# A change to a kernel

A Trainium2 kernel in raw Bass. Each change is traced through the code before it is run; then its result is given, and at the end why.

## The inputs

The reference program's inputs, by name, type and shape:

~~~text
x: float32 [6250, 512]
src: int32 [100000]
dst: int32 [100000]
L0_gnn_W: float32 [512, 512]
L0_gnn_b: float32 [512]
L0_mix_w_qkv: float32 [512, 1536]
L0_mix_w_out: float32 [512, 512]
L0_mix_b_out: float32 [512]
L0_ffn_router_w: float32 [512, 8]
L0_ffn_w1: float32 [8, 512, 256]
L0_ffn_b1: float32 [8, 256]
L0_ffn_w2: float32 [8, 256, 512]
L0_ffn_b2: float32 [8, 512]
L0_ffn_gamma: float32 [8, 512]
L0_ffn_beta: float32 [8, 512]
~~~

## The kernel

This version passes the check below. Parts that the changes do not touch are left out, as marked.

~~~python
from contextlib import ExitStack
import concourse.bass as bass
from concourse import mybir
FP32 = mybir.dt.float32
FP32R = mybir.dt.float32r
BF16 = mybir.dt.bfloat16
I32 = mybir.dt.int32
U32 = mybir.dt.uint32
ALU = mybir.AluOpType
ACT = mybir.ActivationFunctionType
P = 128
N = 6250
D = 512
E = 100000
C = D // P
HEAD = 64
HEADS = D // HEAD
NX = 8
# ... lines 19 to 23 left out
NT = 50
REAL = -(-N // P)
LAST = N - (REAL - 1) * P
WINDOWS = REAL
PAIR = 2 * P
BLOCKS = -(-E // PAIR)
BG = -(-BLOCKS // P)
STEPS = 8
TURNS = -(-(BLOCKS + WINDOWS - 1) // STEPS)
T = TURNS * STEPS
SLOTS = 2 * STEPS
SPLIT = (0, 1, 3, 4, 5, 7)
TILE_SPLIT = len(SPLIT) // 2
MB = 106
# ... lines 38 to 61 left out
        self.eng, self.sem, self.n = eng, sem, 0
# ... lines 63 to 65 left out
    def add(self, ins):
        ins.then_inc(self.sem, 1)
        self.n = self.n + 1
# ... lines 69 to 76 left out
def tile_of(x, t):
    return x[:, bass.ds(t, 1), :].rearrange("p a n -> p (a n)")
def flat(v):
    return v.rearrange("p a b -> p (a b)")
def build(nc, x, src, dst, gW, gb, wqkv, wout, bout, rw, w1, b1, w2, b2, gamma, beta, out):
    with ExitStack() as ctx:
        uid = [0]
        retired = []
        def stage(run, words, *args):
            own = []
            def sem(name):
                uid[0] += 1
                own.append(nc.alloc_semaphore(name=f"{name}_{uid[0]}"))
                return own[-1]
            uid[0] += 1
            with nc.sbuf_tensor(f"scratch_{uid[0]}", [P, words], FP32) as scratch:
                run(nc, sem, d, k, X, Mem(scratch, words), *args)
            for s in retired:
                nc.release_semaphore(s)
            retired[:] = own
            if run is not combine:
                for s in own:
                    nc.gpsimd.sem_clear(s)
        def dram(name, shape, dt=FP32):
            return nc.dram_tensor(name, shape, dt, kind="Internal").ap()
        d = dict(
# ... lines 103 to 107 left out
            xs=dram("xs_scratch", (MB * P, D)),
            ys=dram("ys_scratch", (MB * P, D)),
        )
        big = ctx.enter_context(nc.sbuf_tensor("big", [P, NT * D], FP32))
        X = big[:, :].rearrange("p (t n) -> p t n", n=D)
        KEPT, LATE = 3912, 1264
        keep = Mem(ctx.enter_context(nc.sbuf_tensor("kept", [P, KEPT], FP32)), KEPT)
        k = dict(
            ident=keep.take(P), tri=keep.take(P), ones=keep.take(P), bd=keep.take(P), iota=keep.take(P),
            pidx=keep.take(1), eps=keep.take(1), epsm=keep.take(1), epsz=keep.take(1),
            rowmask=keep.take(NT), stats=keep.take(NT, 6), rstd=keep.take(NT), nmr=keep.take(NT),
            sdeg=keep.take(NT), dinv=keep.take(NT), small=keep.take(8, NT),
# ... lines 120 to 126 stand in the diff
            M1=late.take(NT, NX), M2=late.take(NT, NX), v12=late.take(NT, 2),
            pos=late.take(2, NT, dt=I32), gate=late.take(2, NT),
            expert=late.take(MB, dt=I32), wr=late.take(C, NX),
# ... lines 130 to 134 left out
def prepare(nc, sem, d, k, X, keep, banks, x, src, dst, gW, bout):
    W = keep.take(C, D)
    boutb = keep.take(D)
    xn = [keep.take(D) for _ in range(2)]
    xT = [keep.take(C, P) for _ in range(2)]
    xb = [keep.take(D) for _ in range(2)]
    nat_i = keep.take(BG, PAIR, dt=I32)
    nat_s = keep.take(BG, PAIR)
    nat_d = keep.take(BG, PAIR)
    dT = keep.take(2, BG * P, dt=I32)
    dT2 = keep.take(2, BG * P, dt=I32)
# ... lines 146 to 154 stand in the diff
    onehot = keep.take(BG, T)
    spread = keep.take(2, P)
# ... lines 157 to 164 stand in the diff
    s_iota, s_const = sem("iotas_made"), sem("constants_made")
    s_natd, s_dTp = sem("dst_converted"), sem("dst_transposed")
    s_var, s_sq, s_ln = sem("variances"), sem("std_done"), sem("ln_ready")
    s_xn, s_T, s_xT, s_h, s_hs = sem("xn_made"), sem("xn_transposed"), sem("xT_copied"), sem("h_made"), sem("h_kept")
    s_xb = sem("xb_made")
    s_xTst = [sem(f"xT_stored{u}") for u in range(2)]
# ... lines 171 to 256 stand in the diff
            nc.vector.memset(nat_i, -1).then_inc(s_edges0, 1)
            nc.vector.memset(nat_s.bitcast(I32), 0).then_inc(s_edges0, 1)
            nc.vector.memset(X[:, REAL - 1:NT, :], 0.0).then_inc(s_xz, 1)
            nc.vector.memset(zero, 0.0).then_inc(s_z, 1)
# ... lines 261 to 267 left out
            link(nc.vector.memset(k["bd"][0:HEAD, 0:HEAD], 1.0))
            link(nc.vector.memset(k["bd"][HEAD:P, HEAD:P], 1.0))
            dve.wait_ge(s_iota, 2)
# ... lines 271 to 277 stand in the diff
            dve.sem_inc(s_const, 1)
            dve.wait_ge(s_dst, 48)
            nc.vector.tensor_copy(flat(nat_d), flat(nat_i)).then_inc(s_natd, 1)
            dve.wait_ge(s_dTp, 1)
            for half in range(2):
                link.add(nc.vector.tensor_copy(dT[:, half, :], banks[5 + half][:, :]))
            link.wait()
            link(nc.vector.tensor_single_scalar(flat(dT2), flat(dT), P.bit_length() - 1, ALU.arith_shift_right))
# ... lines 286 to 331 stand in the diff
            pe.sem_inc(s_h, 2)
            pe.sem_inc(s_hs, 2)
            for u in range(2):
                pe.sem_inc(s_xTst[u], 16)
                pe.sem_inc(s_xbst[u], 16)
            pe.wait_ge(s_const, 1)
            pe.wait_ge(s_natd, 1)
            for half in range(2):
                for g in range(BG):
                    last = nc.tensor.transpose(banks[5 + half][:, g * P:(g + 1) * P], nat_d[:, g, half * P:(half + 1) * P], k["ident"])
# ... lines 342 to 366 stand in the diff
        mix_in(nc, sem, d, k, X, keep, Mem(tensor, words, FP32R), banks, wqkv, wout, gb)
def mix_in(nc, sem, d, k, X, keep, rounded, banks, wqkv, wout, gb):
    A = keep.take(2 * C, D)
# ... lines 370 to 375 left out
    xT = keep.take(2, D)
# ... lines 377 to 379 left out
    zero = keep.take(P)
    keep.at = kvm
# ... lines 382 to 397 left out
    s_xT = [sem(f"xT_loaded{u}") for u in range(2)]
    s_K, s_kr, s_k, s_V, s_v, s_kv = (sem(n) for n in ("k_made", "k_read", "k_ready", "v_made", "v_ready", "kv_summed"))
    s_z, s_z1, s_rz = sem("zeros_ready"), sem("norm_read"), sem("norm_inverted")
    s_Z = sem("inverses_spread")
    s_bd, s_Mp, s_M = sem("kv_blocks_ready"), sem("m_made"), sem("m_kept")
    s_xp, s_xb = sem("xT_pair_loaded"), [sem(f"xb_loaded{u}") for u in range(2)]
# ... lines 404 to 410 left out
    with nc.Block() as block:
# ... lines 412 to 443 left out
        def _(pool):
            with pool.Fori(0, TURNS) as i:
                for slot in range(SLOTS):
                    if slot % STEPS == 0:
                        pool.wait_ge(s_idx, 2 * i + slot // STEPS + 1)
                    pool.wait_ge(s_agg, STEPS * i + slot // 2 + 1)
                    pool.sem_inc(s_pc, 1)
                    pool.indirect_dma_start(G[:, slot, :], None, d["h"],
                                            bass.IndirectOffsetOnAxis(ap=idx[:, slot:slot + 1], axis=0)).then_inc(s_g[slot], 16)
# ... lines 453 to 498 left out
                nc.vector.tensor_scalar(idx[:, half * STEPS:(half + 1) * STEPS], k["edge_src"][:, cols], 0.0, None, ALU.add).then_inc(s_idx, 1)
# ... lines 500 to 515 left out
            link(nc.vector.tensor_scalar(sel[:, C - 1, :], k["iota"][0:HEADS, :], float(HEAD), None, ALU.is_ge))
            for c in range(C):
                link(nc.vector.tensor_scalar(sel[:, c, :], sel[:, C - 1, :], 2.0 * c, k["pidx"][0:HEADS, :], ALU.add, ALU.is_equal))
# ... lines 519 to 536 left out
                            nc.vector.scalar_tensor_tensor(tile_of(X, t), gbb, k["sdeg"][:, bass.ds(t, 1)], tile_of(X, t), ALU.mult, ALU.add).then_inc(s_bg, 1)
# ... lines 538 to 584 left out
        def _(pe):
# ... lines 586 to 681 left out
                    for c in range(C):
                        last = nc.tensor.matmul(psO[u][:, :], eq[c // 2][:, c % 2, u * P:(u + 1) * P], M[:, c, :], start=c == 0, stop=c == C - 1)
                    last.then_inc(s_O, 1)
# ... lines 685 to 770 stand in the diff
    xm = [keep.take(D) for _ in range(V)]
    x2 = [keep.take(D) for _ in range(2)]
    xT = [keep.take(C, P) for _ in range(2)]
# ... lines 774 to 777 left out
    S = k["small"]
    psT, psL = banks[0:2], banks[2:4]
    s_w = sem("router_loaded")
    s_xm = [sem(f"xm_loaded{v}") for v in range(V)]
    s_g, s_x1, s_st, s_x1st = sem("gcn_ready"), sem("x1_made"), sem("stats_made"), sem("x1_stored")
    s_var, s_sq, s_ln = sem("variances"), sem("std_done"), sem("ln_ready")
    s_x2, s_T, s_xT, s_L, s_lg = (sem(n) for n in ("x2_made", "x2_transposed", "xT_copied", "logits_made", "logits_kept"))
    s_norm, s_gate, s_e = sem("x_normed"), sem("gate_gaps"), sem("gate_exps")
    s_c, s_ac, s_vc, s_vo = sem("vector_chain"), sem("act_ordered"), sem("choice_chain"), sem("vector_ordered")
    with nc.Block() as block:
        @block.sync
        def _(sp):
            for v in range(V):
                sp.dma_start(xm[v], d["xm"][v * P:(v + 1) * P, :]).then_inc(s_xm[v], 16)
            sp.dma_start(k["wr"], rw.rearrange("(c p) e -> p c e", p=P)).then_inc(s_w, 16)
            def store(t):
                sp.dma_start(d["x1"][bass.ds(t * P, P), :], tile_of(X, t)).then_inc(s_x1st, 16)
            with sp.Fori(0, NT // V - 1) as i:
                for v in range(V):
                    sp.wait_ge(s_x1, V * i + v + 1)
                    store(V * i + v)
                    sp.dma_start(xm[v], d["xm"][bass.ds((V * i + V + v) * P, P), :]).then_inc(s_xm[v], 16)
            for v in range(V):
                sp.wait_ge(s_x1, NT - V + v + 1)
                store(NT - V + v)
            sp.wait_ge(s_x1st, 16 * NT)
# ... lines 804 to 810 left out
                    nc.scalar.activation(g[v], tile_of(X, t), ACT.Relu, scale=k["dinv"][:, bass.ds(t, 1)]).then_inc(s_g, 1)
# ... lines 812 to 819 left out
                    nc.scalar.activation(x2[u], tile_of(X, t), ACT.Identity, bias=k["nmr"][:, bass.ds(t, 1)], scale=k["rstd"][:, bass.ds(t, 1)]).then_inc(s_x2, 1)
# ... lines 821 to 839 left out
                    nc.vector.bn_stats(k["stats"][:, bass.ds(t, 1), :].rearrange("p a s -> p (a s)"), tile_of(X, t)).then_inc(s_st, 1)
# ... lines 841 to 852 left out
                    nc.vector.tensor_scalar(tile_of(X, t), tile_of(X, t), k["rstd"][:, bass.ds(t, 1)], k["nmr"][:, bass.ds(t, 1)], ALU.mult, ALU.add).then_inc(s_norm, 1)
# ... lines 854 to 877 left out
                        then(nc.vector.tensor_scalar(M[:, bass.ds(t, 1), :].rearrange("p a e -> p (a e)"), k["iota"][:, 0:NX], ixf[u][:, m:m + 1],
                                                     k["rowmask"][:, bass.ds(t, 1)], ALU.is_equal, ALU.mult))
# ... lines 880 to 889 left out
        def _(pe):
            pe.sem_inc(s_T, 2)
            pe.sem_inc(s_L, 2)
            pe.sem_inc(s_lg, 2)
            pe.wait_ge(s_w, 16)
            with pe.Fori(0, NT // 2) as i:
                for u in range(2):
                    pe.wait_ge(s_x2, 2 * i + u + 1)
                    for c in range(C):
                        last = nc.tensor.transpose(psT[u][:, c * P:(c + 1) * P], x2[u][:, c * P:(c + 1) * P], k["ident"])
                    last.then_inc(s_T, 1)
                for u in range(2):
                    pe.wait_ge(s_xT, 2 * i + u + 1)
                    pe.wait_ge(s_lg, 2 * i + u + 1)
                    for c in range(C):
                        last = nc.tensor.matmul(psL[u][:, 0:NX], xT[u][:, c, :], k["wr"][:, c, :], start=c == 0, stop=c == C - 1)
                    last.then_inc(s_L, 1)
def dispatch(nc, sem, d, k, X, keep, banks):
# ... lines 908 to 911 left out
    slot = keep.take(2, NT)
    zeros = keep.take(NT)
    cnt, nb, binc, bexc, base = (keep.take(NX) for _ in range(5))
    ni = keep.take(2, NX, dt=I32)
    iota_i = keep.take(P, dt=I32)
    ex = keep.take(MB)
    s_c, s_both, s_ps, s_pos, s_out = sem("vector_chain"), sem("choices_ready"), sem("ranks_made"), sem("slots_ready"), sem("rows_sent")
    with nc.Block() as block:
        @block.vector
        def _(dve):
            link = Chain(dve, s_c)
            nc.vector.memset(zeros, 0.0)
            link(nc.vector.tensor_tensor(flat(both), flat(k["M1"]), flat(k["M2"]), ALU.add))
            dve.sem_inc(s_both, 1)
            dve.wait_ge(s_ps, 1)
            rank = banks[0][:, 0:NT * NX].rearrange("p (t e) -> p t e", e=NX)
            total = banks[1][:, 0:NT * NX].rearrange("p (t e) -> p t e", e=NX)
            for e in range(NX):
                link.add(nc.vector.tensor_tensor_scan(incl[:, :, e], total[:, :, e], zeros, 0.0, ALU.add, ALU.add))
            link.wait()
            link.add(nc.vector.tensor_tensor(pos, incl, rank, ALU.add))
            link(nc.vector.tensor_scalar(ni[:, 0, :], incl[:, NT - 1, :], float(P - 1), None, ALU.add))
            link.add(nc.vector.tensor_tensor(pos, pos, total, ALU.subtract))
            link(nc.vector.tensor_single_scalar(ni[:, 1, :], ni[:, 0, :], P.bit_length() - 1, ALU.arith_shift_right))
            link(nc.vector.tensor_copy(nb, ni[:, 1, :]))
            link(nc.vector.tensor_tensor_scan(binc, nb, zeros[:, 0:NX], 0.0, ALU.add, ALU.add))
            link(nc.vector.tensor_tensor(bexc, binc, nb, ALU.subtract))
            link(nc.vector.tensor_scalar(base, bexc, float(P), None, ALU.mult))
            link(nc.vector.tensor_tensor(pos, pos, base.unsqueeze(1).to_broadcast([P, NT, NX]), ALU.add))
            for m, M in enumerate((k["M1"], k["M2"])):
                link(nc.vector.tensor_tensor(pick[:, m], M, pos, ALU.mult))
# ... lines 943 to 945 left out
            link(nc.vector.tensor_scalar(ex, k["iota"][:, 0:MB], bexc[:, 1:2], None, ALU.is_ge))
            for e in range(2, NX):
                link(nc.vector.scalar_tensor_tensor(ex, k["iota"][:, 0:MB], bexc[:, e:e + 1], ex, ALU.is_ge, ALU.add))
            link(nc.vector.tensor_copy(k["expert"], ex))
        @block.tensor
        def _(pe):
            pe.wait_ge(s_both, 1)
            nc.tensor.matmul(banks[0][:, 0:NT * NX], k["tri"], flat(both), start=True, stop=True)
            nc.tensor.matmul(banks[1][:, 0:NT * NX], k["ones"], flat(both), start=True, stop=True).then_inc(s_ps, 1)
        @block.gpsimd
        def _(pool):
            pool.wait_ge(s_pos, 1)
            for t in range(REAL):
                rows = P if t < REAL - 1 else LAST
                for m in range(2):
                    pool.indirect_dma_start(d["xs"], bass.IndirectOffsetOnAxis(ap=k["pos"][0:rows, m, t:t + 1], axis=0), X[0:rows, t, :], None).then_inc(s_out, 16)
            pool.wait_ge(s_out, 32 * REAL)
def experts(nc, sem, d, k, X, keep, banks, w1, b1, w2, b2, gamma, beta):
# ... lines 964 to 967 left out
    xs = [m.take(D) for _ in range(4)]
    xb = [m.take(D) for _ in range(4)]
    xsT, hb, hT, r, n, g, y = ([m.take(w) for _ in range(2)] for w in (D, F, F, D, D, D, D))
    st, mv, sd, rs, nm = ([m.take(w) for _ in range(2)] for w in (6, 2, 1, 1, 1))
    psX, psH, psG, psY = banks[0:2], banks[2:4], banks[4:6], banks[6:8]
# ... lines 973 to 975 left out
    s_T, s_xT, s_H, s_hb, s_G, s_hT, s_Y = (sem(n) for n in ("x_transposed", "xT_copied", "h_made", "h_biased", "h_transposed", "hT_copied", "y_made"))
    s_xb, s_r, s_v, s_sd, s_y, s_pc = (sem(n) for n in ("x_biased", "r_made", "var_made", "std_made", "y_ready", "pool_ordered"))
    s_st, s_rs, s_nm, s_n, s_g, s_vo = (sem(n) for n in ("stats_made", "rstd_made", "mean_scaled", "normed", "gamma_applied", "vector_ordered"))
    def pipeline(eng, turn, ahead, behind):
        lo, hi = 4 * -(-behind // 4), (MB - ahead) // 4 * 4
# ... lines 981 to 989 left out
    with nc.Block() as block:
        @block.sync
        def _(sp):
            sp.dma_start(flat(b1b), b1.rearrange("(o e) n -> o (e n)", o=1).broadcast_to([P, NX * F])).then_inc(s_bb, 16)
# ... lines 994 to 1089 left out
                        last = nc.tensor.transpose(psX[v][:, c * P:(c + 1) * P], xs[j][:, c * P:(c + 1) * P], k["ident"])
# ... lines 1091 to 1102 left out
                        last = nc.tensor.transpose(psG[v][:, c * P:(c + 1) * P], hb[v][:, c * P:(c + 1) * P], k["ident"])
# ... lines 1104 to 1149 left out
        def _(pool):
            for t in range(REAL):
                r = t % R
                if t >= R:
                    pool.wait_ge(s_o, t - R + 1)
                rows = P if t < REAL - 1 else LAST
                for j, (y, s) in enumerate(((y1, s_y1), (y2, s_y2))):
                    pool.indirect_dma_start(y[r][0:rows, :], None, d["ys"], bass.IndirectOffsetOnAxis(ap=k["pos"][0:rows, j, t:t + 1], axis=0)).then_inc(s[r], 16)
        @block.vector
        def _(dve):
            def tile(t, i, r, rows):
                dve.wait_ge(s_x1[r], 16 * i + 16)
                dve.wait_ge(s_y1[r], 16 * i + 16)
                nc.vector.scalar_tensor_tensor(o1[r][0:rows, :], y1[r][0:rows, :], k["gate"][0:rows, 0, bass.ds(t, 1)], x1[r][0:rows, :], ALU.mult, ALU.add).then_inc(s_o1, 1)
                dve.wait_ge(s_y2[r], 16 * i + 16)
                dve.wait_ge(s_o1, t + 1)
                dve.wait_ge(s_st[r], 16 * i + 16)
                nc.vector.scalar_tensor_tensor(o[r][0:rows, :], y2[r][0:rows, :], k["gate"][0:rows, 1, bass.ds(t, 1)], o1[r][0:rows, :], ALU.mult, ALU.add).then_inc(s_o, 1)
            for r in range(R):
                dve.sem_inc(s_st[r], 16)
            with dve.Fori(0, turns) as i:
                for r in range(R):
                    tile(R * i + r, i, r, P)
            tile(REAL - 1, turns, 0, LAST)
_INS = ["x", "src", "dst", "L0_gnn_W", "L0_gnn_b", "L0_mix_w_qkv", "L0_mix_w_out", "L0_mix_b_out", "L0_ffn_router_w",
        "L0_ffn_w1", "L0_ffn_b1", "L0_ffn_w2", "L0_ffn_b2", "L0_ffn_gamma", "L0_ffn_beta"]
def kernel(**inputs):
# ... lines 1177 to 1181 left out
    for name in _INS:
        a = np.ascontiguousarray(inputs[name])
        arrays[f"in_{name}"] = a
        args.append(nc.dram_tensor(f"in_{name}", a.shape, mybir.dt.from_np(a.dtype), kind="ExternalInput").ap())
    args.append(nc.dram_tensor("out_x", (N, D), FP32, kind="ExternalOutput").ap())
# ... lines 1187 to 1189 left out
~~~

## The check

Each version is built for the chip and then run in the instruction-level simulator with its race detector on. The run must end, and the outputs must be finite and agree with the reference within bounds. A version can fail by a data race, a semaphore race, a deadlock, NaN or inf, wrong values, a read of memory that it has not written, or a refusal by the build. The simulator fills memory that was never written with NaN and refuses most reads of bytes that still belong to an earlier tile.

## Change 1, to the kernel above

~~~diff
--- before.py
+++ after.py
@@ -120,7 +120,7 @@
             win=keep.take(T + STEPS, dt=I32), edge_src=keep.take(2 * (T + STEPS)), edge_dst=keep.take(2 * (T + STEPS)),
         )
         banks = [ctx.enter_context(nc.psum_tensor(f"bank{i}", [P, 512], FP32)) for i in range(8)]
-        stage(prepare, 22000, banks, x, src, dst, gW, bout)
+        stage(prepare, 23600, banks, x, src, dst, gW, bout)
         stage(mix, 11040, banks, wqkv, wout, gb)
         late = Mem(ctx.enter_context(nc.sbuf_tensor("late", [P, LATE], FP32)), LATE)
         k.update(
@@ -146,9 +146,9 @@
     lo = keep.take(2, BG * P, dt=BF16)
     hi = keep.take(2, BG * P, dt=BF16)
     HB = 16
-    onelo = [keep.take(HB, P, dt=BF16) for _ in range(2)]
-    onehi = [keep.take(HB, WINDOWS + 1, dt=BF16) for _ in range(2)]
-    iota_b = keep.take(P, dt=BF16)
+    onelo = [keep.take(P, HB, dt=BF16) for _ in range(2)]
+    onehi = [keep.take(WINDOWS + 1, HB, dt=BF16) for _ in range(2)]
+    iota_b = keep.take(P, HB, dt=BF16)
     iota_i = keep.take(T, dt=I32)
     iota_t = keep.take(T)
     zero = keep.take(D)
@@ -157,8 +157,15 @@
     block_of = keep.take(T)
     over_w = keep.take(T)
     S = k["small"]
-    LOADS = 6
-    per_load = (REAL - 1) // LOADS
+    L = keep.take(5, NT)
+    TURNS_X = NT // 2
+    GRAPH = -(-BLOCKS // HB) // 2
+    assert 2 * GRAPH + 1 >= -(-BLOCKS // HB) and 2 * GRAPH <= TURNS_X
+    STOPS = (0, 4, 8, GRAPH, 14, 16, 18, 20, TURNS_X - 1)
+    SCHEDULE = {14: 1, 16: 2, 18: 3, 20: 4}
+    X_LOADS = (0, 10, 18, 26, 34, 42, REAL - 1)
+    LOADS = len(X_LOADS) - 1
+    NORM = {4: 1, 8: 2, GRAPH: 3, 16: 4, 20: 5}
     s_x = [sem(f"x_loaded{i}") for i in range(LOADS + 1)]
     s_xz, s_edges0, s_w = sem("x_pad_zeroed"), sem("edges_padded"), sem("weights_loaded")
     s_src, s_dst = sem("src_loaded"), sem("dst_loaded")
@@ -171,86 +178,112 @@
     s_xbst = [sem(f"xb_stored{u}") for u in range(2)]
     s_lo, s_hist = sem("onehots_made"), sem("histogram_step")
     s_deg, s_sdeg, s_dinv = sem("degrees_done"), sem("sqrt_degree"), sem("dinv_made")
-    s_sc = [sem(f"h_scaled{u}") for u in range(2)]
-    s_hst, s_z, s_zst = sem("h_stored"), sem("zero_row"), sem("slots_zeroed")
+    s_sc, s_vo = sem("h_scaled"), sem("vector_ordered")
+    s_hst, s_z = sem("h_stored"), sem("zero_row")
     s_c, s_pe, s_sch = sem("vector_chain"), sem("schedule_products"), sem("schedule_tables")
     s_pc, s_ac = sem("pool_ordered"), sem("act_ordered")
     psT, psH, psD, psA, psB = banks[0:2], banks[2:4], banks[4], banks[5], banks[6]
-    x_rows = x
+    s_bout = sem("b_out_loaded")
     full = (BLOCKS - 1) // P * P
     rest = (E // PAIR) - full
     tail = E - (E // PAIR) * PAIR
+    def norm_tiles(n):
+        return slice(X_LOADS[n], X_LOADS[n + 1] if n < LOADS - 1 else NT)
     with nc.Block() as block:
         @block.sync
         def _(sp):
             sp.wait_ge(s_edges0, 2)
-            for a, to, s in ((dst, nat_i, s_dst), (src, nat_s.bitcast(I32), s_src)):
+            def edges(a, to, s):
                 g = full // P
                 sp.dma_start(to[:, 0:g, :], a[0:full * PAIR].rearrange("(g p j) -> p g j", p=P, j=PAIR)).then_inc(s, 16)
                 sp.dma_start(to[0:rest, g, :], a[full * PAIR:(full + rest) * PAIR].rearrange("(p j) -> p j", j=PAIR)).then_inc(s, 16)
                 sp.dma_start(to[rest:rest + 1, g, 0:tail], a[E - tail:E].rearrange("(p j) -> p j", p=1)).then_inc(s, 16)
-            for i in range(LOADS):
-                a = i * per_load
-                sp.dma_start(X[:, a:a + per_load, :], x_rows[a * P:(a + per_load) * P, :].rearrange("(t p) n -> p t n", p=P)).then_inc(s_x[i], 16)
+            def rows(i):
+                a, b = X_LOADS[i], X_LOADS[i + 1]
+                sp.dma_start(X[:, a:b, :], x[a * P:b * P, :].rearrange("(t p) n -> p t n", p=P)).then_inc(s_x[i], 16)
+            edges(dst, nat_i, s_dst)
+            rows(0)
+            sp.dma_start(W, gW.rearrange("(c p) n -> p c n", p=P)).then_inc(s_w, 16)
+            sp.dma_start(boutb, bout.rearrange("(a n) -> a n", a=1).broadcast_to([P, D])).then_inc(s_bout, 16)
+            for i in range(1, LOADS):
+                rows(i)
             sp.wait_ge(s_xz, 1)
             a = (REAL - 1) * P
-            sp.dma_start(X[0:96, REAL - 1, :], x_rows[a:a + 96, :]).then_inc(s_x[LOADS], 16)
-            sp.dma_start(X[96:LAST, REAL - 1, :], x_rows[a + 96:N, :]).then_inc(s_x[LOADS], 16)
-            sp.dma_start(W, gW.rearrange("(c p) n -> p c n", p=P)).then_inc(s_w, 16)
-            sp.dma_start(boutb, bout.rearrange("(a n) -> a n", a=1).broadcast_to([P, D])).then_inc(s_w, 16)
-            sp.wait_ge(s_z, 1)
-            sp.dma_start(d["xs"].rearrange("(b p) n -> p b n", p=P), zero.unsqueeze(1).to_broadcast([P, MB, D])).then_inc(s_zst, 16)
-            with sp.Fori(0, NT // 2) as i:
+            sp.dma_start(X[0:96, REAL - 1, :], x[a:a + 96, :]).then_inc(s_x[LOADS], 16)
+            sp.dma_start(X[96:LAST, REAL - 1, :], x[a + 96:N, :]).then_inc(s_x[LOADS], 16)
+            edges(src, nat_s.bitcast(I32), s_src)
+            def stores(i):
                 for u in range(2):
                     sp.wait_ge(s_xb, 2 * i + u + 1)
                     sp.dma_start(d["xb"][bass.ds((2 * i + u) * P, P), :], xb[u]).then_inc(s_xbst[u], 16)
                     sp.wait_ge(s_xT, 2 * i + u + 1)
                     sp.dma_start(d["xnT"][bass.ds(2 * i + u, 1), :, :].rearrange("a p n -> p (a n)"), flat(xT[u])).then_inc(s_xTst[u], 16)
-            with sp.Fori(0, NT // 2) as i:
-                sp.wait_ge(s_sc[0], i + 1)
-                sp.wait_ge(s_sc[1], i + 1)
+            def store_h(i):
                 sp.dma_start(d["h"][bass.ds(i * 2 * P, 2 * P), :].rearrange("(t p) n -> p t n", p=P), X[:, bass.ds(2 * i, 2), :]).then_inc(s_hst, 16)
+            with sp.Fori(0, GRAPH + 1) as i:
+                stores(i)
+            with sp.Fori(GRAPH + 1, TURNS_X) as i:
+                stores(i)
+                sp.wait_ge(s_hs, 2 * i + 2)
+                store_h(i - 1)
+                sp.wait_ge(s_sc, 2 * i - 2 * GRAPH)
+                store_h(i - GRAPH - 1)
+            sp.wait_ge(s_hs, NT + 2)
+            store_h(TURNS_X - 1)
             for u in range(2):
-                sp.wait_ge(s_xTst[u], 16 * (NT // 2) + 16)
-                sp.wait_ge(s_xbst[u], 16 * (NT // 2) + 16)
-            sp.wait_ge(s_hst, 16 * (NT // 2))
-            sp.wait_ge(s_zst, 16)
+                sp.wait_ge(s_xTst[u], 16 * TURNS_X + 16)
+                sp.wait_ge(s_xbst[u], 16 * TURNS_X + 16)
+            sp.wait_ge(s_hst, 16 * TURNS_X)
         @block.gpsimd
         def _(pool):
             nc.gpsimd.iota(iota_i, [[1, T]], base=0, channel_multiplier=0).then_inc(s_iota, 1)
             nc.gpsimd.iota(dT[:, 0, 0:1], [[1, 1]], base=0, channel_multiplier=1).then_inc(s_iota, 1)
-            pool.wait_ge(s_w, 32)
-            pool.wait_ge(s_x[LOADS], 32)
-            for i in range(LOADS):
-                pool.wait_ge(s_x[i], 16)
-            pool.wait_ge(s_const, 1)
-            with pool.Fori(0, NT // 2) as i:
+            pool.wait_ge(s_bout, 16)
+            def biased(i):
                 for u in range(2):
                     pool.wait_ge(s_xbst[u], 16 * i + 16)
                     pool.sem_inc(s_pc, 1)
                     nc.gpsimd.tensor_tensor(xb[u], tile_of(X, 2 * i + u), boutb, ALU.add).then_inc(s_xb, 1)
+            for n in range(LOADS):
+                pool.wait_ge(s_x[n], 16)
+                with pool.Fori(X_LOADS[n] // 2, X_LOADS[n + 1] // 2) as i:
+                    biased(i)
+            pool.wait_ge(s_x[LOADS], 32)
+            biased(TURNS_X - 1)
         @block.scalar
         def _(act):
-            act.wait_ge(s_var, 1)
-            nc.scalar.activation(S[:, 0, :], S[:, 1, :], ACT.Sqrt, bias=k["eps"]).then_inc(s_sq, 1)
-            act.wait_ge(s_ln, 1)
-            with act.Fori(0, NT // 2) as i:
+            def std(n):
+                act.wait_ge(s_var, n + 1)
+                t = norm_tiles(n)
+                nc.scalar.activation(L[:, 0, t], L[:, 1, t], ACT.Sqrt, bias=k["eps"]).then_inc(s_sq, 1)
+                act.wait_ge(s_ln, n + 1)
+            def pair(i):
                 for u in range(2):
                     act.wait_ge(s_T, 2 * i + u + 1)
                     act.sem_inc(s_ac, 1)
                     nc.scalar.activation(xn[u], tile_of(X, 2 * i + u), ACT.Identity,
                                          bias=k["nmr"][:, bass.ds(2 * i + u, 1)], scale=k["rstd"][:, bass.ds(2 * i + u, 1)]).then_inc(s_xn, 1)
+                for u in range(2):
                     act.wait_ge(s_T, 2 * i + u + 3)
                     act.wait_ge(s_h, 2 * i + u + 1)
                     act.wait_ge(s_xTst[u], 16 * i + 16)
                     nc.scalar.copy(flat(xT[u]), psT[u][:, :]).then_inc(s_xT, 1)
-            act.wait_ge(s_deg, 1)
-            nc.scalar.activation(k["sdeg"], S[:, 2, :], ACT.Sqrt).then_inc(s_sdeg, 1)
-            act.wait_ge(s_dinv, 1)
-            act.wait_ge(s_hs, NT + 2)
-            with act.Fori(0, NT // 2) as i:
-                t = tile_of(X, 2 * i + 1)
-                nc.scalar.activation(t, t, ACT.Identity, scale=k["dinv"][:, bass.ds(2 * i + 1, 1)]).then_inc(s_sc[1], 1)
+            std(0)
+            pair(0)
+            for a, b in zip(STOPS[:-1], STOPS[1:]):
+                if a in NORM:
+                    std(NORM[a])
+                if a == GRAPH:
+                    act.wait_ge(s_deg, 1)
+                    nc.scalar.activation(k["sdeg"], S[:, 2, :], ACT.Sqrt).then_inc(s_sdeg, 1)
+                    act.wait_ge(s_dinv, 1)
+                    act.wait_ge(s_hs, 2 * GRAPH + 2)
+                with act.Fori(a, b) as i:
+                    pair(i + 1)
+                    if a >= GRAPH:
+                        for u in range(2):
+                            t = tile_of(X, 2 * i + u - 2 * GRAPH)
+                            nc.scalar.activation(t, t, ACT.Identity, scale=k["dinv"][:, bass.ds(2 * i + u - 2 * GRAPH, 1)]).then_inc(s_sc, 1)
         @block.vector
         def _(dve):
             link = Chain(dve, s_c)
@@ -271,7 +304,7 @@
             nc.vector.tensor_copy(k["iota"], iota_i[:, 0:P])
             nc.vector.tensor_copy(iota_t, iota_i)
             link(nc.vector.tensor_copy(k["pidx"], dT[:, 0, 0:1]))
-            nc.vector.tensor_copy(iota_b, k["iota"])
+            nc.vector.tensor_copy(iota_b, k["iota"].unsqueeze(2).to_broadcast([P, P, HB]))
             nc.vector.tensor_scalar(k["ident"], k["iota"], k["pidx"], None, ALU.is_equal)
             nc.vector.tensor_scalar(k["tri"], k["iota"], k["pidx"], None, ALU.is_gt)
             link(nc.vector.tensor_scalar(k["rowmask"][:, REAL - 1:REAL], k["pidx"], float(LAST), None, ALU.is_lt))
@@ -286,46 +319,66 @@
             link(nc.vector.tensor_copy(flat(hi), flat(dT2)))
             link(nc.vector.tensor_single_scalar(flat(dT2), flat(dT), P - 1, ALU.bitwise_and))
             link(nc.vector.tensor_copy(flat(lo), flat(dT2)))
-            for i in range(LOADS + 1):
-                dve.wait_ge(s_x[i], 16 if i < LOADS else 32)
-                for t in range(i * per_load, min((i + 1) * per_load, NT)):
-                    last = nc.vector.bn_stats(k["stats"][:, t, :], X[:, t, :])
+            def norm(n):
+                t = norm_tiles(n)
+                ln_stats(nc, link, k, L, t)
+                dve.sem_inc(s_var, 1)
+                dve.wait_ge(s_sq, n + 1)
+                ln_scales(nc, link, k, L, t)
+                dve.sem_inc(s_ln, 1)
+            def onehots(n, r, u):
+                dve.wait_ge(s_hist, n + 1)
+                nc.vector.tensor_tensor(onelo[u], lo[:, u, bass.ds(r * HB, HB)].unsqueeze(1).to_broadcast([P, P, HB]), iota_b, ALU.is_equal)
+                nc.vector.tensor_tensor(onehi[u], hi[:, u, bass.ds(r * HB, HB)].unsqueeze(1).to_broadcast([P, WINDOWS + 1, HB]),
+                                        iota_b[:, 0:WINDOWS + 1, :], ALU.is_equal).then_inc(s_lo, 1)
+            def keep_h(t, u, scaled):
+                dve.wait_ge(s_h, t + 3)
+                dve.wait_ge(s_xb, t + 1)
+                nc.vector.tensor_scalar(tile_of(X, t), psH[u][:, :], k["dinv"][:, bass.ds(t, 1)] if scaled else 1.0, None, ALU.mult).then_inc(s_hs, 1)
+            dve.wait_ge(s_x[0], 16)
+            for t in range(X_LOADS[1]):
+                last = nc.vector.bn_stats(k["stats"][:, t, :], X[:, t, :])
             link(last)
-            ln_stats(nc, link, k, S)
-            dve.sem_inc(s_var, 1)
-            dve.wait_ge(s_sq, 1)
-            ln_scales(nc, link, k, S)
-            dve.sem_inc(s_ln, 1)
-            with dve.Fori(0, NT // 2) as i:
-                for u in range(2):
-                    dve.wait_ge(s_hist, 2 * i + u + 1)
-                    nc.vector.tensor_tensor(
-                        onelo[u],
-                        lo[:, u, bass.ds(i * HB, HB)].unsqueeze(2).to_broadcast([P, HB, P]),
-                        iota_b.unsqueeze(1).to_broadcast([P, HB, P]),
-                        ALU.is_equal)
-                    nc.vector.tensor_tensor(
-                        onehi[u],
-                        hi[:, u, bass.ds(i * HB, HB)].unsqueeze(2).to_broadcast([P, HB, WINDOWS + 1]),
-                        iota_b[:, 0:WINDOWS + 1].unsqueeze(1).to_broadcast([P, HB, WINDOWS + 1]),
-                        ALU.is_equal).then_inc(s_lo, 1)
-                for u in range(2):
-                    dve.wait_ge(s_h, 2 * i + u + 3)
-                    dve.wait_ge(s_xb, 2 * i + u + 1)
-                    nc.vector.tensor_scalar(tile_of(X, 2 * i + u), psH[u][:, :], 1.0, None, ALU.mult).then_inc(s_hs, 1)
-            dve.wait_ge(s_hist, 3 + NT)
-            nc.vector.memset(S[:, 2, :], 1.0)
-            link(nc.vector.tensor_copy(S[:, 3, :], psD[:, 0:NT]))
-            link(nc.vector.tensor_scalar(S[:, 2, 0:WINDOWS], S[:, 3, 0:WINDOWS], 1.0, 1e-12, ALU.add, ALU.max))
-            dve.sem_inc(s_deg, 1)
-            dve.wait_ge(s_sdeg, 1)
-            link(nc.vector.reciprocal(k["dinv"], k["sdeg"]))
-            dve.sem_inc(s_dinv, 1)
-            dve.wait_ge(s_hs, NT + 2)
-            with dve.Fori(0, NT // 2) as i:
-                t = tile_of(X, 2 * i)
-                nc.vector.tensor_scalar(t, t, k["dinv"][:, bass.ds(2 * i, 1)], None, ALU.mult).then_inc(s_sc[0], 1)
-            schedule_vector(nc, dve, link, k, S, nat_s, nat_d, nat_i, iota_t, onehot, over_w, spread, block_of, banks, s_src, s_pe, s_sch)
+            norm(0)
+            onehots(0, 0, 0)
+            for a, b in zip(STOPS[:-1], STOPS[1:]):
+                if a in NORM:
+                    dve.wait_ge(s_vo, 2 * a)
+                    norm(NORM[a])
+                if a == GRAPH:
+                    onehots(4 * GRAPH + 1, 2 * GRAPH, 1)
+                    nc.vector.memset(S[:, 2, :], 1.0)
+                    dve.wait_ge(s_hist, 3 + 4 * GRAPH + 2)
+                    link(nc.vector.tensor_copy(S[:, 3, :], psD[:, 0:NT]))
+                    link(nc.vector.tensor_scalar(S[:, 2, 0:WINDOWS], S[:, 3, 0:WINDOWS], 1.0, 1e-12, ALU.add, ALU.max))
+                    dve.sem_inc(s_deg, 1)
+                    dve.wait_ge(s_sdeg, 1)
+                    link(nc.vector.reciprocal(k["dinv"], k["sdeg"]))
+                    dve.sem_inc(s_dinv, 1)
+                    schedule_vector(0, nc, dve, link, k, S, nat_s, nat_d, nat_i, iota_t, onehot, over_w, spread, block_of, banks, s_src, s_pe, s_sch)
+                if a in SCHEDULE:
+                    schedule_vector(SCHEDULE[a], nc, dve, link, k, S, nat_s, nat_d, nat_i, iota_t, onehot, over_w, spread, block_of, banks, s_src, s_pe, s_sch)
+                if 2 * a + X_LOADS[1] in X_LOADS[:-1]:
+                    n = X_LOADS.index(2 * a + X_LOADS[1])
+                    dve.wait_ge(s_x[n], 16)
+                    if n == LOADS - 1:
+                        dve.wait_ge(s_x[LOADS], 32)
+                with dve.Fori(a, b) as i:
+                    if a < GRAPH:
+                        onehots(4 * i + 1, 2 * i, 1)
+                    keep_h(2 * i, 0, a >= GRAPH)
+                    if a < GRAPH:
+                        onehots(4 * i + 2, 2 * i + 1, 0)
+                        onehots(4 * i + 3, 2 * i + 1, 1)
+                    keep_h(2 * i + 1, 1, a >= GRAPH)
+                    if a < GRAPH:
+                        onehots(4 * i + 4, 2 * i + 2, 0)
+                    if a < 20:
+                        for u in range(2):
+                            nc.vector.bn_stats(k["stats"][:, bass.ds(2 * i + X_LOADS[1] + u, 1), :].rearrange("p a s -> p (a s)"), tile_of(X, 2 * i + X_LOADS[1] + u)).then_inc(s_vo, 1)
+            for u in range(2):
+                keep_h(NT - 2 + u, u, True)
+            schedule_vector(5, nc, dve, link, k, S, nat_s, nat_d, nat_i, iota_t, onehot, over_w, spread, block_of, banks, s_src, s_pe, s_sch)
         @block.tensor
         def _(pe):
             pe.sem_inc(s_T, 2)
@@ -342,25 +395,43 @@
             last.then_inc(s_dTp, 1)
             pe.wait_ge(s_z, 1)
             nc.tensor.matmul(psD[:, 0:WINDOWS + 1], zero[:, 0:P], zero[:, 0:WINDOWS + 1], start=True, stop=False).then_inc(s_hist, 2)
-            pe.wait_ge(s_w, 32)
-            with pe.Fori(0, NT // 2) as i:
-                for u in range(2):
-                    pe.wait_ge(s_xn, 2 * i + u + 1)
-                    for c in range(C):
-                        last = nc.tensor.transpose(psT[u][:, c * P:(c + 1) * P], xn[u][:, c * P:(c + 1) * P], k["ident"])
-                    last.then_inc(s_T, 1)
-                for u in range(2):
-                    pe.wait_ge(s_lo, 2 * i + u + 1)
-                    for j in range(HB):
-                        last = nc.tensor.matmul(psD[:, 0:WINDOWS + 1], onelo[u][:, j, :], onehi[u][:, j, :], start=False, stop=False)
-                    last.then_inc(s_hist, 1)
-                    pe.wait_ge(s_xT, 2 * i + u + 1)
-                    pe.wait_ge(s_hs, 2 * i + u + 1)
-                    for c in range(C):
-                        last = nc.tensor.matmul(psH[u][:, :], xT[u][:, c, :], W[:, c, :], start=c == 0, stop=c == C - 1)
-                    last.then_inc(s_h, 1)
-            nc.tensor.matmul(psD[:, 0:WINDOWS + 1], zero[:, 0:P], zero[:, 0:WINDOWS + 1], start=False, stop=True).then_inc(s_hist, 1)
-            schedule_tensor(nc, pe, k, S, nat_i, nat_d, onehot, over_w, spread, banks, s_pe, s_sch)
+            pe.wait_ge(s_w, 16)
+            def transpose(t, u):
+                pe.wait_ge(s_xn, t + 1)
+                for c in range(C):
+                    last = nc.tensor.transpose(psT[u][:, c * P:(c + 1) * P], xn[u][:, c * P:(c + 1) * P], k["ident"])
+                last.then_inc(s_T, 1)
+            def count(n, u):
+                pe.wait_ge(s_lo, n + 1)
+                for j in range(HB):
+                    last = nc.tensor.matmul(psD[:, 0:WINDOWS + 1], onelo[u][:, :, j], onehi[u][:, :, j], start=False, stop=False)
+                last.then_inc(s_hist, 1)
+            def product(t, u):
+                pe.wait_ge(s_xT, t + 1)
+                pe.wait_ge(s_hs, t + 1)
+                for c in range(C):
+                    last = nc.tensor.matmul(psH[u][:, :], xT[u][:, c, :], W[:, c, :], start=c == 0, stop=c == C - 1)
+                last.then_inc(s_h, 1)
+            for u in range(2):
+                transpose(u, u)
+            for a, b in zip(STOPS[:-1], STOPS[1:]):
+                if a == GRAPH:
+                    for u in range(2):
+                        count(4 * GRAPH + u, u)
+                    nc.tensor.matmul(psD[:, 0:WINDOWS + 1], zero[:, 0:P], zero[:, 0:WINDOWS + 1], start=False, stop=True).then_inc(s_hist, 1)
+                if a in SCHEDULE:
+                    schedule_tensor(SCHEDULE[a], nc, pe, k, S, nat_i, nat_d, onehot, over_w, spread, banks, s_pe, s_sch)
+                with pe.Fori(a, b) as i:
+                    for u in range(2):
+                        if a < GRAPH:
+                            count(4 * i + 2 * u, 0)
+                        product(2 * i + u, u)
+                        transpose(2 * i + 2 + u, u)
+                        if a < GRAPH:
+                            count(4 * i + 2 * u + 1, 1)
+            for u in range(2):
+                product(NT - 2 + u, u)
+            schedule_tensor(5, nc, pe, k, S, nat_i, nat_d, onehot, over_w, spread, banks, s_pe, s_sch)
 def mix(nc, sem, d, k, X, keep, banks, wqkv, wout, gb):
     words = SLOTS * D + SLOTS * P + 4 * D
     with nc.sbuf_tensor("rounded", [P, words], FP32R) as tensor:
@@ -685,86 +756,97 @@
             with pe.Fori(2 * KV, TURNS) as i:
                 for s in range(STEPS):
                     step(i, s)
-def ln_stats(nc, link, k, S):
+def ln_stats(nc, link, k, S, t=slice(0, NT)):
     st = k["stats"].rearrange("p t c -> p c t")
-    link.add(nc.vector.tensor_tensor(S[:, 2, :], st[:, 1, :], st[:, 4, :], ALU.add))
-    link.add(nc.vector.tensor_tensor(S[:, 3, :], st[:, 1, :], st[:, 4, :], ALU.subtract))
-    link(nc.vector.tensor_tensor(S[:, 4, :], st[:, 2, :], st[:, 5, :], ALU.add))
-    link.add(nc.vector.tensor_scalar(S[:, 2, :], S[:, 2, :], 0.5, None, ALU.mult))
-    link(nc.vector.scalar_tensor_tensor(S[:, 3, :], S[:, 3, :], 0.25, S[:, 3, :], ALU.mult, ALU.mult))
-    link(nc.vector.scalar_tensor_tensor(S[:, 1, :], S[:, 4, :], 1.0 / D, S[:, 3, :], ALU.mult, ALU.add))
-def ln_scales(nc, link, k, S):
-    link(nc.vector.reciprocal(k["rstd"], S[:, 0, :]))
-    link(nc.vector.scalar_tensor_tensor(k["nmr"], S[:, 2, :], -1.0, k["rstd"], ALU.mult, ALU.mult))
-def schedule_vector(nc, dve, link, k, S, nat_s, nat_d, nat_i, iota_t, onehot, over_w, spread, block_of, banks, s_src, s_pe, s_sch):
+    link.add(nc.vector.tensor_tensor(S[:, 2, t], st[:, 1, t], st[:, 4, t], ALU.add))
+    link.add(nc.vector.tensor_tensor(S[:, 3, t], st[:, 1, t], st[:, 4, t], ALU.subtract))
+    link(nc.vector.tensor_tensor(S[:, 4, t], st[:, 2, t], st[:, 5, t], ALU.add))
+    link.add(nc.vector.tensor_scalar(S[:, 2, t], S[:, 2, t], 0.5, None, ALU.mult))
+    link(nc.vector.scalar_tensor_tensor(S[:, 3, t], S[:, 3, t], 0.25, S[:, 3, t], ALU.mult, ALU.mult))
+    link(nc.vector.scalar_tensor_tensor(S[:, 1, t], S[:, 4, t], 1.0 / D, S[:, 3, t], ALU.mult, ALU.add))
+def ln_scales(nc, link, k, S, t=slice(0, NT)):
+    link(nc.vector.reciprocal(k["rstd"][:, t], S[:, 0, t]))
+    link(nc.vector.scalar_tensor_tensor(k["nmr"][:, t], S[:, 2, t], -1.0, k["rstd"][:, t], ALU.mult, ALU.mult))
+def schedule_vector(part, nc, dve, link, k, S, nat_s, nat_d, nat_i, iota_t, onehot, over_w, spread, block_of, banks, s_src, s_pe, s_sch):
     W = WINDOWS + 1
     col = [S[0:W, 4, i:i + 1] for i in range(12)]
     cnt, start, end, first, last_, nb, t0, t1, bm, some = col[:10]
     ints = S[0:W, 5, 0:4].bitcast(I32)
     ps = banks[5]
-    dve.wait_ge(s_src, 48)
-    nc.vector.memset(k["edge_src"], 0.0)
-    nc.vector.memset(k["edge_dst"], -1.0)
-    nc.vector.memset(k["win"], 0)
-    nc.vector.tensor_copy(nat_i.bitcast(FP32), nat_s.bitcast(I32)).then_inc(s_sch, 1)
-    dve.wait_ge(s_pe, 1)
-    link(nc.vector.tensor_copy(cnt, ps[0:W, 0:1]))
-    dve.sem_inc(s_sch, 1)
-    dve.wait_ge(s_pe, 2)
-    link(nc.vector.tensor_copy(start, ps[0:W, 1:2]))
-    link(nc.vector.tensor_tensor(end, start, cnt, ALU.add))
-    link.add(nc.vector.tensor_copy(ints[:, 0:1], start))
-    link(nc.vector.tensor_scalar(ints[:, 1:2], end, -1.0, None, ALU.add))
-    link(nc.vector.tensor_single_scalar(ints[:, 2:4], ints[:, 0:2], PAIR.bit_length() - 1, ALU.arith_shift_right))
-    link.add(nc.vector.tensor_copy(first, ints[:, 2:3]))
-    link.add(nc.vector.tensor_copy(last_, ints[:, 3:4]))
-    link(nc.vector.tensor_scalar(some, cnt, 0.0, None, ALU.is_gt))
-    link(nc.vector.tensor_scalar(nb, last_, first, 1.0, ALU.subtract, ALU.add))
-    link(nc.vector.tensor_tensor(nb, nb, some, ALU.mult))
-    dve.sem_inc(s_sch, 1)
-    dve.wait_ge(s_pe, 3)
-    link(nc.vector.tensor_copy(t0, ps[0:W, 2:3]))
-    link.add(nc.vector.tensor_tensor(t1, t0, nb, ALU.add))
-    link(nc.vector.tensor_tensor(bm, first, t0, ALU.subtract))
-    link.add(nc.vector.tensor_scalar(over_w[0:W, :], iota_t[0:W, :], t0, None, ALU.is_ge))
-    link.add(nc.vector.tensor_scalar(spread[0:W, 0, :], k["ones"][0:W, :], bm, None, ALU.mult))
-    link(nc.vector.tensor_scalar(spread[0:W, 1, :], k["ones"][0:W, :], k["pidx"][0:W, :], None, ALU.mult))
-    link(nc.vector.scalar_tensor_tensor(over_w[0:W, :], iota_t[0:W, :], t1, over_w[0:W, :], ALU.is_lt, ALU.mult))
-    dve.sem_inc(s_sch, 1)
-    dve.wait_ge(s_pe, 4)
-    link.add(nc.vector.tensor_tensor(block_of, ps[:, 0:T], iota_t, ALU.add))
-    link.add(nc.vector.tensor_copy(k["win"][:, 0:T], banks[6][:, 0:T]))
-    link(nc.vector.tensor_scalar(over_w, banks[6][:, 0:T], float(P), None, ALU.mult))
-    for g in range(BG):
-        last = nc.vector.tensor_scalar(onehot[:, g, :], block_of, float(-P * g), k["pidx"], ALU.add, ALU.is_equal)
-    last.then_inc(s_sch, 1)
-    for half in range(2):
-        to = k["edge_src"].rearrange("p (t h) -> p h t", h=2)[:, half, 0:T]
-        dve.wait_ge(s_pe, 5 + half)
-        nc.vector.tensor_copy(to, banks[5 + half][:, 0:T])
-    for half in range(2):
-        to = k["edge_dst"].rearrange("p (t h) -> p h t", h=2)[:, half, 0:T]
-        dve.wait_ge(s_pe, 7 + half)
-        nc.vector.tensor_tensor(to, banks[2 + half][:, 0:T], over_w, ALU.subtract)
-def schedule_tensor(nc, pe, k, S, nat_i, nat_d, onehot, over_w, spread, banks, s_pe, s_sch):
+    if part == 0:
+        dve.wait_ge(s_src, 48)
+        nc.vector.memset(k["edge_src"], 0.0)
+        nc.vector.memset(k["edge_dst"], -1.0)
+        nc.vector.memset(k["win"], 0)
+        nc.vector.tensor_copy(nat_i.bitcast(FP32), nat_s.bitcast(I32)).then_inc(s_sch, 1)
+    if part == 1:
+        dve.wait_ge(s_pe, 1)
+        link(nc.vector.tensor_copy(cnt, ps[0:W, 0:1]))
+        dve.sem_inc(s_sch, 1)
+    if part == 2:
+        dve.wait_ge(s_pe, 2)
+        link(nc.vector.tensor_copy(start, ps[0:W, 1:2]))
+        link(nc.vector.tensor_tensor(end, start, cnt, ALU.add))
+        link.add(nc.vector.tensor_copy(ints[:, 0:1], start))
+        link(nc.vector.tensor_scalar(ints[:, 1:2], end, -1.0, None, ALU.add))
+        link(nc.vector.tensor_single_scalar(ints[:, 2:4], ints[:, 0:2], PAIR.bit_length() - 1, ALU.arith_shift_right))
+        link.add(nc.vector.tensor_copy(first, ints[:, 2:3]))
+        link.add(nc.vector.tensor_copy(last_, ints[:, 3:4]))
+        link(nc.vector.tensor_scalar(some, cnt, 0.0, None, ALU.is_gt))
+        link(nc.vector.tensor_scalar(nb, last_, first, 1.0, ALU.subtract, ALU.add))
+        link(nc.vector.tensor_tensor(nb, nb, some, ALU.mult))
+        dve.sem_inc(s_sch, 1)
+    if part == 3:
+        dve.wait_ge(s_pe, 3)
+        link(nc.vector.tensor_copy(t0, ps[0:W, 2:3]))
+        link.add(nc.vector.tensor_tensor(t1, t0, nb, ALU.add))
+        link(nc.vector.tensor_tensor(bm, first, t0, ALU.subtract))
+        link.add(nc.vector.tensor_scalar(over_w[0:W, :], iota_t[0:W, :], t0, None, ALU.is_ge))
+        link.add(nc.vector.tensor_scalar(spread[0:W, 0, :], k["ones"][0:W, :], bm, None, ALU.mult))
+        link(nc.vector.tensor_scalar(spread[0:W, 1, :], k["ones"][0:W, :], k["pidx"][0:W, :], None, ALU.mult))
+        link(nc.vector.scalar_tensor_tensor(over_w[0:W, :], iota_t[0:W, :], t1, over_w[0:W, :], ALU.is_lt, ALU.mult))
+        dve.sem_inc(s_sch, 1)
+    if part == 4:
+        dve.wait_ge(s_pe, 4)
+        link.add(nc.vector.tensor_tensor(block_of, ps[:, 0:T], iota_t, ALU.add))
+        link.add(nc.vector.tensor_copy(k["win"][:, 0:T], banks[6][:, 0:T]))
+        link(nc.vector.tensor_scalar(over_w, banks[6][:, 0:T], float(P), None, ALU.mult))
+        for g in range(BG):
+            last = nc.vector.tensor_scalar(onehot[:, g, :], block_of, float(-P * g), k["pidx"], ALU.add, ALU.is_equal)
+        last.then_inc(s_sch, 1)
+    if part == 5:
+        for half in range(2):
+            to = k["edge_src"].rearrange("p (t h) -> p h t", h=2)[:, half, 0:T]
+            dve.wait_ge(s_pe, 5 + half)
+            nc.vector.tensor_copy(to, banks[5 + half][:, 0:T])
+        for half in range(2):
+            to = k["edge_dst"].rearrange("p (t h) -> p h t", h=2)[:, half, 0:T]
+            dve.wait_ge(s_pe, 7 + half)
+            nc.vector.tensor_tensor(to, banks[(7, 4)[half]][:, 0:T], over_w, ALU.subtract)
+def schedule_tensor(part, nc, pe, k, S, nat_i, nat_d, onehot, over_w, spread, banks, s_pe, s_sch):
     W = WINDOWS + 1
     nat_f = nat_i.bitcast(FP32)
     ps = banks[5]
-    pe.wait_ge(s_sch, 1)
-    nc.tensor.matmul(ps[0:W, 0:1], S[:, 3, 0:W], k["ones"][:, 0:1], start=True, stop=True).then_inc(s_pe, 1)
-    pe.wait_ge(s_sch, 2)
-    nc.tensor.matmul(ps[0:W, 1:2], k["tri"][0:W, 0:W], S[0:W, 4, 0:1], start=True, stop=True).then_inc(s_pe, 1)
-    pe.wait_ge(s_sch, 3)
-    nc.tensor.matmul(ps[0:W, 2:3], k["tri"][0:W, 0:W], S[0:W, 4, 5:6], start=True, stop=True).then_inc(s_pe, 1)
-    pe.wait_ge(s_sch, 4)
-    nc.tensor.matmul(ps[:, 0:T], spread[0:W, 0, :], over_w[0:W, :], start=True, stop=True)
-    nc.tensor.matmul(banks[6][:, 0:T], spread[0:W, 1, :], over_w[0:W, :], start=True, stop=True).then_inc(s_pe, 1)
-    pe.wait_ge(s_sch, 5)
-    for table, first in ((nat_f, 5), (nat_d, 2)):
-        for half in range(2):
-            for g in range(BG):
-                last = nc.tensor.matmul(banks[first + half][:, 0:T], table[:, g, half * P:(half + 1) * P], onehot[:, g, :], start=g == 0, stop=g == BG - 1)
-            last.then_inc(s_pe, 1)
+    if part == 1:
+        pe.wait_ge(s_sch, 1)
+        nc.tensor.matmul(ps[0:W, 0:1], S[:, 3, 0:W], k["ones"][:, 0:1], start=True, stop=True).then_inc(s_pe, 1)
+    if part == 2:
+        pe.wait_ge(s_sch, 2)
+        nc.tensor.matmul(ps[0:W, 1:2], k["tri"][0:W, 0:W], S[0:W, 4, 0:1], start=True, stop=True).then_inc(s_pe, 1)
+    if part == 3:
+        pe.wait_ge(s_sch, 3)
+        nc.tensor.matmul(ps[0:W, 2:3], k["tri"][0:W, 0:W], S[0:W, 4, 5:6], start=True, stop=True).then_inc(s_pe, 1)
+    if part == 4:
+        pe.wait_ge(s_sch, 4)
+        nc.tensor.matmul(ps[:, 0:T], spread[0:W, 0, :], over_w[0:W, :], start=True, stop=True)
+        nc.tensor.matmul(banks[6][:, 0:T], spread[0:W, 1, :], over_w[0:W, :], start=True, stop=True).then_inc(s_pe, 1)
+    if part == 5:
+        pe.wait_ge(s_sch, 5)
+        for table, first in ((nat_f, (5, 6)), (nat_d, (7, 4))):
+            for half in range(2):
+                for g in range(BG):
+                    last = nc.tensor.matmul(banks[first[half]][:, 0:T], table[:, g, half * P:(half + 1) * P], onehot[:, g, :], start=g == 0, stop=g == BG - 1)
+                last.then_inc(s_pe, 1)
 def route(nc, sem, d, k, X, keep, banks, rw):
     V = 5
     g = [keep.take(D) for _ in range(V)]
~~~

### Trace

1. Hunks, in order.
   - Scratch for `prepare` goes from 22000 to 23600 words.
   - `onelo`, `onehi` and `iota_b` become index-major, with `HB` innermost.
   - `L`, `STOPS`, `SCHEDULE`, `X_LOADS` and `NORM` are new.
   - Semaphores: `s_sc` becomes one semaphore, `s_vo` and `s_bout` appear, `s_zst` goes.
   - SP: loads are reordered, `src` comes late, `h` stores are interleaved, and the DMA of `zero` into `d["xs"]` is removed.
   - Pool: waits are split per load and `s_const` is dropped.
   - ACT, DVE and PE: norm, histogram and products are split over `STOPS`.
   - `ln_*` take a slice, and the schedule functions are cut into parts 0 to 5. The last tables move from banks 2, 3 to 7, 4.

2. Constants. REAL = 49, LAST = 106, BLOCKS = 391, BG = 4, T = 440. `GRAPH` = 25 // 2 = 12 and `TURNS_X` = 25, so the assert reads 25 >= 25 and 24 <= 25. STOPS = 0, 4, 8, 12, 14, 16, 18, 20, 24.

3. Space. The takes in `prepare` add up as follows:
   - W 2048, boutb 512, xn/xT/xb 3072, nat tables 3072, dT and dT2 2048;
   - lo/hi 1024, onelo 2048, onehi 800, iota_b 1024, iota_i and iota_t 880;
   - zero 512, onehot 1760, spread 256, block_of and over_w 880, L 256.

   The total is 20192 words, under 23600. SBUF in bytes: big 102400 + kept 15648 + scratch 94400 = 212448. The Trainium skill gives 224 KiB less a 16 KiB descriptor scratch, which is 212992. It fits with 544 bytes over; small constants of the builder are not printed.

4. Is every one-hot made and counted once? `onehots(0, 0, 0)` comes first; trip i makes 4i+1 to 4i+4, so i = 11 ends at n = 48 (r = 24), and the stop at 12 makes 49. PE counts 4i to 4i+3, then 48 and 49. Reusing a buffer needs count n-2, that is s_hist = 2 + (n-1) = n+1, which is the wait. The final value is 2 + 50 + 1 = 53, and DVE waits `3 + 4 * GRAPH + 2` = 53. Slice `[:, :, j]` steps 16 elements in the free dimension, with partitions in dim 0. These counts hold.

5. Are the statistics ready before use? Tiles 0 to 9 come from load 0. Trip i reads tiles 2i+10 and 2i+11. The load waits fall at a = 0, 4, 8, 12, 16 (tiles 10, 18, 26, 34, 42), and the last also takes `s_x[LOADS]` at 32, which covers tile 48. `s_vo` at a = 4 is 8, so tiles 10..17 are done for `norm(1)`; at 20 it is 40, so tiles 42..49 are done. ACT after stop 4 makes pairs 5..8, tiles 10..17; after 20, pairs 21..24, tiles 42..49. Each slice is ready in time.

6. Does the psT/xT/psH ring hold? Transpose t+2 overwrites `psT[u]`; before it PE runs `product(t)`, which waits `s_xT >= t+1`, so the ACT copy is done. `product(t)` waits `s_hs >= t+1`, keep_h(t-2) with the initial 2. `keep_h(t)` waits `s_h >= t+3`, product t, and `s_xb >= t+1`, Pool's read of the tile. Closed by those waits.

7. Can the stops deadlock? At a = 4, DVE has finished keep_h(7) and enters `norm(1)`. ACT reaches `std(1)` after pair 4, which needs transposes 8, 9 and products 6, 7, all in PE trip i = 3 and needing only onehots up to 15. At 12, ACT needs `s_hs` 26 = 2 + 24, already made, and `s_deg` needs count 49, whose onehot DVE makes after `norm(3)`. PE part p waits `s_sch` p, raised one stop earlier; `s_pe` rises 1, 2, 3, 4 and then 5..8. No cycle appears.

8. Do SP's `h` stores match? At i = 13 SP waits hs >= 28 (tiles through 25) and stores pair 12, then waits `s_sc >= 2` and stores pair 0. At i = 24 it waits 50 and 24, for pairs 23 and 11. The tail waits 52 for pair 24. That is 12 + 12 + 1 = 25 stores, as `16 * TURNS_X` asks. ACT scales tiles 0..23; DVE scales from 24 on. All tiles are scaled once.

9. Does part 5 collide in PSUM? Bank 7 has no earlier printed user in `prepare`. Bank 4 was read by the copy into `S[:, 3, :]`, before part 0 raises `s_sch`; PE waits `s_sch` 5. Each table's first matmul has start=True. `S` rows 3..5 are no longer touched by the norms, which use `L`. Safe.

10. Pool without `s_const`: it reads X, `boutb` and writes `xb`. The loops cover pairs 0..23, and `biased(24)` follows `s_x[LOADS]` 32, whose DMAs follow `s_xz`, so tile 49's zeros are ordered too.

11. The removed block in SP: `sp.dma_start(d["xs"].rearrange(...), zero...)` went, with its `s_zst` wait. Who else writes `d["xs"]`? It is an Internal DRAM tensor of MB * P = 13568 rows. The printed writer is in `dispatch`: `pool.indirect_dma_start(d["xs"], ... X[0:rows, t, :], None)`, 2 * 6250 = 12500 rows. At least 1068 rows get no write. No added line in the diff zeroes them, and the old line was the one that did.

12. Are those rows read? `base` is P times a rounded-up block count, so each expert's last block can have padding, and spare blocks may follow. `experts` works in whole blocks: `xs = [m.take(D) ...]` and `nc.tensor.transpose(psX[v][...], xs[j][:, c * P:(c + 1) * P], k["ident"])` over all partitions, and its pipeline runs to MB. The load line itself is left out, but nothing printed masks rows. Memory never written holds NaN, so the load of a padded block reads NaN rows.

13. Could the NaN stay harmless, since `combine` gathers only real slots? The Trainium skill describes the PE transpose as a matmul with identity; the contraction runs over the block's rows, so NaN times 0 could reach real tokens as well. Even if the transpose only moves data, the padded rows are read as NaN, which counts as NaN on the way.

14. Weighing: the ring, stops, counts and banks hold. The one fault found is the lost zero fill of `xs`, certain on every schedule and first met in `experts`. Since unwritten memory is filled with NaN, the likely form is NaN in the run; a report of an unwritten read is the nearest alternative. The forecast is a failure by NaN.

Verdict before the run: it produces NaN or inf (chance of passing: 8 in 100).

### Result

The version produced NaN or inf.

~~~text
NonfiniteError: xs_scratch has 13312 nan elements, 20.3125%
~~~

## Trying a fix

Step 11 found this fault: `xs` lost its zero fill. The message's 13312 elements are 26 rows of `D` = 512, and 20.3125% makes the checked access 65536 elements, one `P` by `D` block. Its padding rows were never written.

~~~diff
--- before.py
+++ after.py
@@ -180,5 +180,5 @@
     s_deg, s_sdeg, s_dinv = sem("degrees_done"), sem("sqrt_degree"), sem("dinv_made")
     s_sc, s_vo = sem("h_scaled"), sem("vector_ordered")
-    s_hst, s_z = sem("h_stored"), sem("zero_row")
+    s_hst, s_z, s_zst = sem("h_stored"), sem("zero_row"), sem("slots_zeroed")
     s_c, s_pe, s_sch = sem("vector_chain"), sem("schedule_products"), sem("schedule_tables")
     s_pc, s_ac = sem("pool_ordered"), sem("act_ordered")
@@ -213,4 +213,6 @@
             sp.dma_start(X[96:LAST, REAL - 1, :], x[a + 96:N, :]).then_inc(s_x[LOADS], 16)
             edges(src, nat_s.bitcast(I32), s_src)
+            sp.wait_ge(s_z, 1)
+            sp.dma_start(d["xs"].rearrange("(b p) n -> p b n", p=P), zero.unsqueeze(1).to_broadcast([P, MB, D])).then_inc(s_zst, 16)
             def stores(i):
                 for u in range(2):
@@ -235,4 +237,5 @@
                 sp.wait_ge(s_xbst[u], 16 * TURNS_X + 16)
             sp.wait_ge(s_hst, 16 * TURNS_X)
+            sp.wait_ge(s_zst, 16)
         @block.gpsimd
         def _(pool):
~~~

The fill writes all 13568 rows of `xs` before `prepare` ends, so the later scatter in `dispatch` leaves zeros in the padding. `s_z` is raised by a memset right behind the one for `s_xz`, so SP cannot deadlock there, and `zero` is only read afterwards. One semaphore is added and no scratch. The remaining risk is a wrong value or a fault in `combine` that the NaN hid, which the recounted steps make small. Chance of passing: 90 in 100.

The patched version passed the check.

The run confirms that zeroing all of `d["xs"]` before `dispatch` scatters into it removes the NaN, and that no second fault was hidden in the checked run; the patched version was not run on a chip. It cures the fault, but takes back the change's removal of the fill from `prepare`. `dispatch` is another place to mend: a zeroed row there, stored over all rows of `d["xs"]` and waited for before the scatter is issued, should also do (not run).

## Why change 1 failed

The rule that decides the case comes from the check's text: memory never written holds NaN. A scratch read in whole blocks must therefore be filled wherever the scatter leaves gaps. Before the change, the whole-tensor store and SP's closing wait on `s_zst` in `prepare` supplied this before any scatter.

On a chip the rows would hold leftover bytes. Padding rows are not gathered, but the Trainium skill describes a PE transpose as a MATMUL against an identity. Whether leftover NaN rows would harm real tokens is unclear (not run).

The trace in hindsight. The forecast was right. Step 11 decided it: 13568 rows against 12500 written leaves 1068, and no added line zeroes them.

Step 12 rested on a left-out load line and pipeline for "Are those rows read?"; the result supports that a 128-row block of `xs` is read with unwritten rows. Step 13's spread of NaN to real tokens was a guess and stays open, since the report names `xs_scratch` itself. Step 14's alternative, a report of an unwritten read, did not occur. The patched version's pass agrees with its claim that the one fault found was the lost fill.

To carry over. When a change removes an initialising DMA of a DRAM scratch that a later scatter fills only in part, count the rows the scatter writes against the rows read in whole blocks, and look for another line that fills the rest before the read.
